# A change to a kernel

A Trainium2 kernel in Tile for eight cores. Each change is traced through the code before it is run; then its result is given, and at the end why.

## The inputs

From the reference program:

~~~python
kernel_name = 'mk_adj_preln_d2_adj_r2_cf1ab8'
~~~

The reference program's inputs, by name, type and shape, before any split over the cores:

~~~text
x: bfloat16 [4096, 128]
adj: bfloat16 [4096, 4096]
L0_gnn_W: bfloat16 [128, 128]
L0_gnn_a: bfloat16 [256, 1]
L1_gnn_v_node_feats: bfloat16 [4096, 128]
L1_gnn_uv_W1: bfloat16 [128, 128]
L1_gnn_uv_b1: bfloat16 [128]
L1_gnn_uv_W2: bfloat16 [128, 128]
L1_gnn_uv_b2: bfloat16 [128]
L1_gnn_uv_W3: bfloat16 [128, 128]
L1_gnn_uv_b3: bfloat16 [128]
L1_gnn_vu_W1: bfloat16 [128, 128]
L1_gnn_vu_b1: bfloat16 [128]
L1_gnn_vu_W2: bfloat16 [128, 128]
L1_gnn_vu_b2: bfloat16 [128]
L1_gnn_vu_W3: bfloat16 [128, 128]
L1_gnn_vu_b3: bfloat16 [128]
~~~

## The kernel

This version passes the check below.

~~~python
from concourse import mybir
from concourse.masks import make_identity
BF = mybir.dt.bfloat16
F32 = mybir.dt.float32
I32 = mybir.dt.int32
ALU = mybir.AluOpType
ACT = mybir.ActivationFunctionType
AX = mybir.AxisListType
ET = mybir.EngineType
C8 = ("core_a", "core_b", "hbm")
G8 = [list(range(8))]
NEG = -9.0e15
TOP = 30.0
HIGH = 68.0
LOW = -76.0
def input_shard_spec():
    return {"adj": (C8, None), "x": (C8, None)}
def kernel(tc, ins, outs):
    nc = tc.nc
    adj, x, out = ins["adj"], ins["x"], outs[0]
    PE, DVE, SC, PL, SP = nc.tensor, nc.vector, nc.scalar, nc.gpsimd, nc.sync
    with tc.sbuf_pool(name="cst", bufs=1) as cst, tc.sbuf_pool(name="l0", bufs=1) as l0, \
            tc.sbuf_pool(name="rot", bufs=2) as rot:
        ms = tc.manual_schedule()
        ms.__enter__()
        xs = cst.tile([128, 4, 128], BF, name="xs")
        SP.dma_start(out=xs[:], in_=x[:, :].rearrange("(p b) f -> p b f", p=128))
        W = cst.tile([128, 128], BF, name="W")
        SC.dma_start(out=W[:], in_=ins["L0_gnn_W"][:, :])
        a2 = cst.tile([128, 2], BF, name="a2")
        SP.dma_start(out=a2[:], in_=ins["L0_gnn_a"][:, :].rearrange("(c p) o -> p (c o)", p=128))
        av = adj[:, :].rearrange("(p b) j -> p b j", p=128)
        chunks = [rot.tile([128, 4, 512], BF, name=f"ch{R}", tag="ch", bufs=4) for R in range(4)]
        def load_chunk(R):
            SP.dma_start(out=chunks[R][:], in_=av[:, :, R * 512:(R + 1) * 512])
        for R in range(4):
            load_chunk(R)
        wt = {}
        for pre in ("uv", "vu"):
            for i in (1, 2, 3):
                wt[pre, i] = (cst.tile([128, 128], BF, name=f"{pre}W{i}"),
                              cst.tile([128, 1] if i < 3 else [1, 128], BF, name=f"{pre}b{i}"))
        def load_weights():
            for pre in ("uv", "vu"):
                for i in (1, 2, 3):
                    t, tb = wt[pre, i]
                    if (pre, i) == ("uv", 1):
                        PL.memset(t[0:1, 0:1], 0.0)
                    SP.dma_start(out=t[:], in_=ins[f"L1_gnn_{pre}_W{i}"][:, :])
                    bsrc = ins[f"L1_gnn_{pre}_b{i}"]
                    SP.dma_start(out=tb[:], in_=bsrc[:].rearrange("(p o) -> p o", o=1) if i < 3 else bsrc[:].rearrange("(o f) -> o f", o=1))
        zeros = cst.tile([128, 512], BF, name="zeros")
        DVE.memset(zeros[:], 0.0)
        ones = cst.tile([1, 128], BF, name="ones")
        DVE.memset(ones[:], 1.0)
        tiny = cst.tile([1, 132], BF, name="tiny")
        DVE.memset(tiny[:], 0.0)
        DVE.memset(tiny[:, 128:129], 1e-37)
        onesc = cst.tile([128, 1], F32, name="onesc")
        DVE.memset(onesc[:], 1.0)
        warm = cst.tile([1, 128], BF, name="warm")
        SC.activation(warm[:], ones[:], ACT.Exp)
        mhalf = cst.tile([128, 4], F32, name="mhalf")
        DVE.memset(mhalf[:], -0.5)
        ident = cst.tile([128, 128], BF, name="ident")
        make_identity(nc, ident[:])
        ident32 = cst.tile([128, 128], F32, name="ident32")
        PL.tensor_copy(ident32[:], ident[:])
        nident32 = cst.tile([128, 128], F32, name="nident32")
        PL.tensor_scalar(nident32[:], ident[:], -1.0, None, op0=ALU.mult)
        onesr = cst.tile([1, 128], F32, name="onesr")
        PL.memset(onesr[:], 1.0)
        topr = cst.tile([1, 128], F32, name="topr")
        PL.memset(topr[:], TOP)
        AT = [l0.tile([128, 4, 512], BF, name=f"AT{R}") for R in range(8)]
        Mp = [rot.tile([128, 8, 512], BF, name=f"M{R}", tag="M", bufs=4) for R in range(4)]
        M = [Mp[R // 2][:, (R % 2) * 4:(R % 2) * 4 + 4, :] for R in range(8)]
        x1 = [cst.tile([128, 128], F32, name=f"x1_{b}") for b in range(4)]
        hwA = l0.tile([128, 8, 4, 128], BF, name="hwA")
        hws = [l0.tile([128, 4, 128], BF, name=f"hws{R}") for R in range(8)]
        sA = l0.tile([128, 8, 4, 2], BF, name="sA")
        s2A = l0.tile([128, 8, 4, 2], BF, name="s2A")
        fA = l0.tile([128, 8, 3], F32, name="fA")
        onesb = cst.tile([128, 1], BF, name="onesb")
        DVE.memset(onesb[:], 1.0)
        eA = l0.tile([128, 8, 4], F32, name="eA")
        e2A = l0.tile([128, 8, 4, 2], F32, name="e2A")
        uA = [[l0.tile([128, 8, 128], BF, name=f"uA{r}_{t}") for t in range(4)] for r in range(5)]
        oA = [l0.tile([128, 8, 2, 128], BF, name=f"oA{t}") for t in range(2)]
        bufs = [sA, s2A, fA, hwA, eA, e2A] + [t for row in uA for t in row] + oA
        cm = tc.collective(replica_groups=G8, shared_outs=[t[:] for t in bufs], sems=38)
        cc = cm.__enter__()
        def ln_stats(src, n):
            st = rot.tile([128, n, 6], F32, name="st", tag="st")
            mv = rot.tile([128, n, 2], F32, name="mv", tag="mv")
            rs = rot.tile([128, n], F32, name="rs", tag="rs")
            for b in range(n):
                DVE.bn_stats(st[:, b, :], src[:, b, :])
                DVE.bn_aggr(mv[:, b, :], st[:, b, :])
            PL.tensor_scalar(rs[:], mv[:, :, 1], 1e-5, None, op0=ALU.add)
            PL.tensor_tensor(out=rs[:], in0=rs[:], in1=mhalf[:, 0:n], op=ALU.pow)
            return mv, rs
        with tc.psum_pool(name="pe", bufs=1) as pse, tc.psum_pool(name="pt", bufs=4) as pst, \
                tc.psum_pool(name="pm", bufs=2) as psm:
            epx = pse.tile([128, 160], F32, name="epx")
            ep, mx = epx[:, 0:32].rearrange("p (b c) -> p b c", c=8), epx[:, 32:160]
            wu = psm.tile([128, 512], F32, name="wu", tag="wu", bufs=1)
            def warmup(n):
                for i in range(n):
                    PE.matmul(wu[:], zeros[:, 0:128], zeros[:], start=True, stop=True)
            warmup(5)
            PE.matmul(epx[:], zeros[:, 0:128], zeros[:, 0:160], start=True, stop=False, skip_group_check=True)
            mv, rs = ln_stats(xs, 4)
            wT_ps = psm.tile([128, 128], BF, name="wTps", tag="m")
            PE.transpose(wT_ps[:], W[:], ident[:])
            wT = l0.tile([128, 128], BF, name="wT")
            SC.copy(wT[:], wT_ps[:])
            w12_ps = psm.tile([128, 2, 128], F32, name="w12ps", tag="m")
            warmup(1)
            for c in range(2):
                PE.matmul(w12_ps[:, c, :], a2[:, c:c + 1].to_broadcast([128, 128]), wT[:], start=True, stop=True)
            warmup(3)
            w12 = l0.tile([128, 2, 128], F32, name="w12")
            SC.copy(w12[:], w12_ps[:])
            r32 = l0.tile([128, 4, 128], F32, name="r32")
            for b in range(4):
                DVE.tensor_scalar(r32[:, b, :], xs[:, b, :], mv[:, b, 0:1], 0.0, op0=ALU.subtract, op1=ALU.max)
            def scores(c, name):
                s_r = l0.tile([128, 4], F32, name="sr" + name)
                for b in range(4):
                    jk = rot.tile([128, 128], F32, name="jk", tag="jk")
                    DVE.tensor_tensor_reduce(out=jk[:], in0=r32[:, b, :], in1=w12[:, c, :], scale=1.0, scalar=0.0,
                                             op0=ALU.mult, op1=ALU.add, accum_out=s_r[:, b:b + 1])
                sx = l0.tile([128, 4, 2], BF, name="sx" + name)
                s32 = l0.tile([128, 4], F32, name="s32" + name)
                DVE.tensor_tensor(out=s32[:], in0=s_r[:], in1=rs[:], op=ALU.mult)
                DVE.tensor_tensor(out=sx[:, :, 0], in0=s_r[:], in1=rs[:], op=ALU.mult)
                DVE.tensor_tensor(out=sx[:, :, 1], in0=s32[:], in1=sx[:, :, 0], op=ALU.subtract)
                return sx
            sx = scores(0, "1")
            inc = cc.remote_dma_broadcast_einops(sA[:], sx[:], remote_sem=cc.sems[0], repeat="R p b f -> S p R b f")
            cc.wait_inc(cc.sems[0], inc, acquire=[sA[:]])
            h = l0.tile([128, 4, 128], BF, name="h")
            for b in range(4):
                PL.tensor_scalar(h[:, b, :], r32[:, b, :], rs[:, b:b + 1], None, op0=ALU.mult)
            ng = l0.tile([128, 8], F32, name="ng")
            def neg_act(R):
                jn = rot.tile([128, 4, 512], BF, name="jn", tag="jn", bufs=1)
                SC.activation(jn[:], AT[R][:], ACT.Relu, scale=-1e30, accum_out=ng[:, R:R + 1])
            tpd = {}
            def trans_pe(R):
                tps = tpd[R] = []
                for t2 in range(2):
                    tp = pst.tile([128, 2, 512], BF, name="tp", tag="tp")
                    for tt in range(2):
                        t = t2 * 2 + tt
                        for b in range(4):
                            PE.transpose(tp[:, tt, b * 128:(b + 1) * 128], chunks[R][:, b, t:t + 509:4], ident[:])
                    tps.append(tp)
                if R < 4:
                    chunks.append(rot.tile([128, 4, 512], BF, name=f"ch{R + 4}", tag="ch", bufs=4))
                    if R == 0:
                        DVE.memset(chunks[4][0:1, 0, 0:2], 0.0)
                    load_chunk(R + 4)
            def trans_post(R):
                tps = tpd[R]
                lo, hi = slice(0, 2), slice(2, 4)
                SC.copy(AT[R][:, lo, :], tps[0][:])
                if R == 7:
                    DVE.tensor_scalar(M[R][:, hi, :], tps[1][:], 0.0, None, op0=ALU.is_gt)
                    SC.copy(AT[R][:, hi, :], tps[1][:])
                    DVE.tensor_scalar(M[R][:, lo, :], AT[R][:, lo, :], 0.0, None, op0=ALU.is_gt)
                    return
                if R > 0:
                    DVE.tensor_copy(AT[R][:, hi, :], tps[1][:])
                else:
                    SC.copy(AT[R][:, hi, :], tps[1][:])
                for sl in (lo, hi):
                    DVE.tensor_scalar(M[R][:, sl, :], AT[R][:, sl, :], 0.0, None, op0=ALU.is_gt)
            def trans(R):
                trans_pe(R)
                trans_post(R)
            def epass(R):
                for t in (0, 1, 2, 3) if R < 7 else (2, 3, 0, 1):
                    for b in range(4):
                        last = R == 7 and t == 1 and b == 3
                        PE.matmul(ep[:, b, 0:2], M[R][:, t, b * 128:(b + 1) * 128], sA[:, R, t, :], start=False, stop=last, skip_group_check=True)
            for R in range(4):
                trans(R)
            epass(0)
            hT_ps = psm.tile([128, 4, 128], BF, name="hTps", tag="m")
            for b in range(4):
                PE.transpose(hT_ps[:, b, :], h[:, b, :], ident[:])
            hT = l0.tile([128, 4, 128], BF, name="hT")
            SC.copy(hT[:], hT_ps[:])
            trans(4)
            hw_ps = psm.tile([128, 4, 128], F32, name="hwps", tag="m")
            for b in range(4):
                PE.matmul(hw_ps[:, b, :], hT[:, b, :], W[:], start=True, stop=True)
            hw = l0.tile([128, 4, 128], BF, name="hw")
            SC.copy(hw[:], hw_ps[:])
            inc = cc.remote_dma_broadcast_einops(hwA[:], hw[:], remote_sem=cc.sems[1], repeat="R p b f -> S p R b f")
            cc.wait_inc(cc.sems[1], inc, acquire=[hwA[:]])
            load_weights()
            epass(1)
            trans(5)
            epass(2)
            PE.matmul(mx, onesr[:], topr[:], start=False, stop=False, skip_group_check=True)
            trans(6)
            epass(3)
            trans(7)
            warmup(1)
            for R in range(4, 8):
                epass(R)
            e0 = l0.tile([128, 4], F32, name="e0")
            DVE.tensor_reduce(out=e0[:], in_=ep[:, :, 0:2], axis=AX.X, op=ALU.add)
            e1 = l0.tile([128, 4], F32, name="e1")
            DVE.scalar_tensor_tensor(e1[:], e0[:], 0.2, e0[:], op0=ALU.mult, op1=ALU.max)
            inc = cc.remote_dma_broadcast_einops(eA[:], e1[:], remote_sem=cc.sems[2], repeat="R p b -> S p R b")
            cc.wait_inc(cc.sems[2], inc, acquire=[eA[:]])
            warmup(2)
            pmax = l0.tile([128, 1], F32, name="pmax")
            DVE.tensor_reduce(out=pmax[:], in_=e1[:], axis=AX.X, op=ALU.max)
            PE.matmul(mx, pmax[:].to_broadcast([128, 128]), nident32[:], start=False, stop=True, skip_group_check=True)
            nsh = l0.tile([128, 1], F32, name="nsh")
            DVE.tensor_reduce(out=nsh[:], in_=mx, axis=AX.X, op=ALU.min)
            warmup(4)
        with tc.psum_pool(name="px", bufs=1) as psx, tc.psum_pool(name="pq", bufs=3) as psq:
            fw = {p: {} for p in ("uv", "vu")}
            G = [psx.tile([128, 132], F32, name=f"G{b}", tag=f"X{b}") for b in range(4)]
            for b in range(4):
                PE.matmul(G[b][:], ones[:], tiny[:], start=True, stop=False, skip_group_check=True)
            w32 = l0.tile([128, 8, 4], F32, name="w32")
            SC.activation(w32[:], eA[:], ACT.Exp, bias=nsh[:])
            w = l0.tile([128, 8, 4], BF, name="w")
            def hw_scale(k):
                R, t = k // 4, k % 4
                (DVE if k < 20 else PL).tensor_scalar(hws[R][:, t, :], hwA[:, R, t, :], w32[:, R, t:t + 1], None, op0=ALU.mult)
            for k in list(range(8)) + list(range(20, 32)):
                hw_scale(k)
            DVE.tensor_copy(w[:], w32[:])
            zf = l0.tile([128, 3], F32, name="zf")
            pm = l0.tile([128, 2], F32, name="pm")
            def ev(name, shape, dt, ps, scale=None):
                t = cst.tile(shape, dt, name=name)
                if scale is None:
                    DVE.tensor_copy(t[:], ps[:])
                else:
                    DVE.tensor_scalar(t[:], ps[:], scale, None, op0=ALU.mult)
                return t
            def p_tr(p, i):
                ps = psq.tile([128, 128], BF, name="trps", tag="q")
                PE.transpose(ps[:], wt[p, i][0][:], ident[:])
                fw[p][f"W{i}T"] = ev(f"{p}W{i}T", [128, 128], BF, ps)
            def p_mm(p, key, lhsT, rhs, shape, dt=BF):
                ps = psq.tile(shape, F32, name="mmps", tag="q")
                PE.matmul(ps[:], lhsT, rhs, start=True, stop=True)
                fw[p][key] = ev(p + key, shape, dt, ps, 0.01)
            def p_c2(p):
                f = fw[p]
                p_mm(p, "c2a", wt[p, 2][0][:], wt[p, 1][1][:], [128, 1], F32)
                c2 = cst.tile([128, 1], F32, name=p + "c2")
                DVE.tensor_tensor(out=c2[:], in0=f["c2a"][:], in1=wt[p, 2][1][:], op=ALU.add)
                f["c2b"] = cst.tile([128, 1], BF, name=p + "c2b")
                DVE.tensor_copy(f["c2b"][:], c2[:])
                f["b1s"] = cst.tile([128, 1], F32, name=p + "b1s")
                DVE.tensor_scalar(f["b1s"][:], wt[p, 1][1][:], 0.99, None, op0=ALU.mult)
                f["c2s"] = cst.tile([128, 1], F32, name=p + "c2s")
                DVE.tensor_scalar(f["c2s"][:], c2[:], 0.99, None, op0=ALU.mult)
            def p_c3(p):
                f = fw[p]
                p_mm(p, "c3a", f["c2b"][:].to_broadcast([128, 128]), wt[p, 3][0][:], [128, 128], F32)
                b3_ps = psq.tile([128, 128], F32, name="b3ps", tag="q")
                PE.matmul(b3_ps[:], ones[:], wt[p, 3][1][:], start=True, stop=True)
                f["c3"] = cst.tile([128, 128], F32, name=p + "c3")
                DVE.tensor_tensor(out=f["c3"][:], in0=b3_ps[:], in1=f["c3a"][:], op=ALU.add)
            prep = [lambda p=p, i=i: p_tr(p, i) for p in ("uv", "vu") for i in (1, 2)]
            for p in ("uv", "vu"):
                prep.append(lambda p=p: p_mm(p, "W12", fw[p]["W1T"][:], wt[p, 2][0][:], [128, 128]))
                prep.append(lambda p=p: p_mm(p, "W23", fw[p]["W2T"][:], wt[p, 3][0][:], [128, 128]))
                prep.append(lambda p=p: p_c2(p))
            for p in ("uv", "vu"):
                prep.append(lambda p=p: p_mm(p, "W123", fw[p]["W1T"][:], fw[p]["W23"][:], [128, 128]))
                prep.append(lambda p=p: p_c3(p))
            incs = {}
            def send(r, b, src):
                incs[r, b] = cc.remote_dma_broadcast_einops(uA[r][b][:], src[:], remote_sem=cc.sems[4 + 4 * r + b], repeat="R p f -> S p R f")
            def arrive(r, b):
                cc.wait_inc(cc.sems[4 + 4 * r + b], incs[r, b], acquire=[uA[r][b][:]])
            tl = {}
            def tail_a(b):
                rz = rot.tile([128, 1], F32, name="rz", tag="rz")
                mv = rot.tile([128, 2], F32, name="mvt", tag="mvt")
                st = rot.tile([128, 6], F32, name="stt", tag="stt")
                rst = rot.tile([128, 1], F32, name="rst", tag="rst")
                rl = rot.tile([128, 128], F32, name="rl", tag="rl")
                DVE.reciprocal(rz[:], G[b][:, 128:129])
                DVE.scalar_tensor_tensor(x1[b][:], G[b][:, 0:128], rz[:], xs[:, b, :], op0=ALU.mult, op1=ALU.add)
                DVE.bn_stats(st[:], x1[b][:])
                DVE.bn_aggr(mv[:], st[:])
                DVE.tensor_scalar(rst[:], mv[:, 1:2], 1e-5, None, op0=ALU.add)
                PL.tensor_tensor(out=rst[:], in0=rst[:], in1=mhalf[:, 0:1], op=ALU.pow)
                DVE.tensor_scalar(rl[:], x1[b][:], mv[:, 0:1], 0.0, op0=ALU.subtract, op1=ALU.max)
                tl[b] = rl, rst
            def tail_s(b, tag):
                rl, rst = tl[b]
                u = rot.tile([128, 128], BF, name="u0", tag=f"{tag}{b}")
                DVE.tensor_scalar(u[:], rl[:], rst[:], None, op0=ALU.mult)
                return u
            gi, zq, step = 0, [], 0
            def gmm(k, b):
                R, t = k // 4, k % 4
                bl = slice(b * 128, (b + 1) * 128)
                PE.matmul(G[b][:, 0:128], AT[R][:, t, bl], hws[R][:, t, :], start=False, stop=k == 31, skip_group_check=True)
                zq.append((k, b))
            def zmm(n):
                while zq and n > 0:
                    n -= 1
                    k, b = zq.pop(0)
                    R, t = k // 4, k % 4
                    PE.matmul(G[b][:, 128:129], M[R][:, t, b * 128:(b + 1) * 128], w[:, R, t:t + 1], start=False, stop=k == 31, skip_group_check=True)
            for R in range(8):
                neg_act(R)
            nk = 8
            for k in range(16):
                for b in range(4):
                    gmm(k, b)
                    if k >= 6:
                        zmm(1)
                while nk < min(20, 2 * k + 10):
                    hw_scale(nk)
                    nk += 1
                if k >= 3 and prep:
                    prep.pop(0)()
            while prep:
                prep.pop(0)()
            DVE.tensor_reduce(out=pm[:, 0:1], in_=eA[:], axis=AX.XY, op=ALU.max)
            DVE.tensor_reduce(out=pm[:, 1:2], in_=eA[:], axis=AX.XY, op=ALU.min)
            DVE.tensor_scalar(zf[:, 0:1], pm[:, 0:1], nsh[:], HIGH, op0=ALU.add, op1=ALU.is_gt)
            DVE.tensor_scalar(zf[:, 1:2], pm[:, 1:2], nsh[:], LOW, op0=ALU.add, op1=ALU.is_lt)
            zold, zq = zq, []
            for b in range(4):
                zq += [v for v in zold if v[1] == b]
                for k in range(16, 32):
                    gmm(k, b)
                    zmm(2)
                zmm(99)
                tail_a(b)
                if b > 0:
                    send(0, b - 1, tail_s(b - 1, "un"))
            send(0, 3, tail_s(3, "un"))
            DVE.tensor_reduce(out=zf[:, 2:3], in_=ng[:], axis=AX.X, op=ALU.max)
            inc = cc.remote_dma_broadcast_einops(fA[:], zf[:], remote_sem=cc.sems[28], repeat="R p c -> S p R c")
            cc.wait_inc(cc.sems[28], inc, acquire=[fA[:]])
            fm = l0.tile([128, 1], F32, name="fm")
            DVE.tensor_reduce(out=fm[:], in_=fA[:], axis=AX.XY, op=ALU.max)
            flag = l0.tile([1, 1], I32, name="flag")
            def set_flag():
                fl_ps = psq.tile([1, 1], F32, name="flps", tag="s", bufs=1)
                PE.matmul(fl_ps[:], onesc[:], fm[:], start=True, stop=True)
                DVE.tensor_scalar(flag[:], fl_ps[:], 0.0, None, op0=ALU.is_gt)
            def send_slow(r, b, src):
                incs["slow", r, b] = cc.remote_dma_broadcast_einops(uA[r][b][:], src[:], remote_sem=cc.sems[32 + r], repeat="R p f -> S p R f")
            def arrive_slow(r):
                cc.wait_inc(cc.sems[32 + r], sum(incs["slow", r, b] for b in range(4)), acquire=[uA[r][b][:] for b in range(4)])
            X = [g[:, 0:128] for g in G]
            st = {}
            def unit(r, t, b, slow):
                S = st.setdefault((r, slow), dict(seen=[0] * 4, xb={}, p1={}, p2={}, arrived=set()))
                if t not in S["arrived"]:
                    S["arrived"].add(t)
                    if not slow:
                        arrive(r, t)
                for R in range(8):
                    k = S["seen"][b]
                    PE.matmul(X[b], uA[r][t][:, R, :], AT[R][:, t, b * 128:(b + 1) * 128], start=k == 0, stop=k == 31)
                    S["seen"][b] += 1
                if k == 31:
                    S["xb"][b] = rot.tile([128, 128], BF, name="xb", tag=f"xb{b}")
                    DVE.tensor_copy(S["xb"][b][:], X[b])
            def mlp(r, g, b, slow):
                S = st[r, slow]
                p = "uv" if r % 2 == 0 else "vu"
                W1, W2, W3 = (wt[p, i][0] for i in (1, 2, 3))
                f = fw[p]
                xb, p1, p2 = S["xb"], S["p1"], S["p2"]
                q = psq.tile([128, 128], F32, name=f"q{g}", tag="q")
                if g == 1:
                    PE.matmul(q[:], W1[:], xb[b][:], start=True, stop=True)
                    p1[b] = rot.tile([128, 128], BF, name="p1", tag=f"p1{b}")
                    SC.activation(p1[b][:], q[:], ACT.Relu, bias=f["b1s"][:], scale=0.99)
                elif g == 2:
                    PE.matmul(q[:], f["W12"][:], xb[b][:], start=True, stop=False)
                    PE.matmul(q[:], W2[:], p1[b][:], start=False, stop=True)
                    p2[b] = rot.tile([128, 128], BF, name="p2", tag=f"p2{b}")
                    SC.activation(p2[b][:], q[:], ACT.Relu, bias=f["c2s"][:], scale=0.99)
                else:
                    PE.matmul(q[:], xb[b][:], f["W123"][:], start=True, stop=False)
                    PE.matmul(q[:], p1[b][:], f["W23"][:], start=False, stop=False)
                    PE.matmul(q[:], p2[b][:], W3[:], start=False, stop=True)
                    z3 = rot.tile([128, 128], F32, name="z3", tag=f"z3{b}")
                    un = rot.tile([128, 128], BF, name="un", tag=f"un{b}")
                    DVE.tensor_tensor(out=z3[:], in0=q[:], in1=f["c3"][:], op=ALU.add)
                    if r < 4:
                        DVE.scalar_tensor_tensor(un[:], z3[:], 0.01, z3[:], op0=ALU.mult, op1=ALU.max)
                        (send_slow if slow else send)(r + 1, b, un)
                    else:
                        DVE.scalar_tensor_tensor(z3[:], z3[:], 0.01, z3[:], op0=ALU.mult, op1=ALU.max)
                        DVE.tensor_tensor(out=un[:], in0=z3[:], in1=x1[b][:], op=ALU.add)
                        incs[5, b] = cc.remote_dma_broadcast_einops(oA[b // 2][:, :, b % 2, :], un[:], remote_sem=cc.sems[30] if slow else cc.sems[24 + b],
                                                                    repeat="R p f -> S p R f")
            FLOW = ["00", "p1", "10", "p2", "01", "p3", "11", "20", "21", "02", "12", "30", "31", "m10", "22", "m11", "m20", "32", "m21", "m30",
                    "03", "m12", "m31", "13", "m22", "23", "m32", "33"]
            def flow(r):
                for tok in FLOW:
                    if tok[0] == "p":
                        if r > 0:
                            mlp(r - 1, int(tok[1]), 3, False)
                    elif tok[0] == "m":
                        mlp(r, int(tok[1]), int(tok[2]), False)
                    else:
                        if r == 0 and tok == "22":
                            set_flag()
                        unit(r, int(tok[0]), int(tok[1]), False)
            def slow_round(r):
                arrive_slow(r)
                for b in range(4):
                    for t in range(4):
                        unit(r, t, b, True)
                for g in (1, 2, 3):
                    for b in range(4):
                        mlp(r, g, b, True)
            flow(0)
            rv = nc.values_load(flag[:], engines=(ET.PE, ET.DVE, ET.Activation, ET.Pool), min_val=0, max_val=1)
            with tc.If(rv > 0, preferred_fallthrough_block=False) as cmp:
                sx2 = scores(1, "2")
                inc = cc.remote_dma_broadcast_einops(s2A[:], sx2[:], remote_sem=cc.sems[29], repeat="R p b f -> S p R b f")
                cc.wait_inc(cc.sems[29], inc, acquire=[s2A[:]])
                en = psq.tile([128, 4, 8], F32, name="en", tag="q")
                PE.matmul(en[:].rearrange("p b c -> p (b c)"), zeros[:, 0:128], zeros[:, 0:32], start=True, stop=False, skip_group_check=True)
                for R in range(8):
                    N = rot.tile([128, 4, 512], BF, name="N", tag="N", bufs=2)
                    Mr = rot.tile([128, 4, 512], BF, name="Mr", tag="jn2", bufs=2)
                    DVE.tensor_scalar(N[:], AT[R][:], 0.0, None, op0=ALU.is_lt)
                    DVE.tensor_scalar(Mr[:], AT[R][:], 0.0, None, op0=ALU.is_gt)
                    for t in range(4):
                        for b in range(4):
                            bl = slice(b * 128, (b + 1) * 128)
                            for o, m, sv in ((0, N, sA), (2, N, s2A), (4, Mr, s2A)):
                                PE.matmul(en[:, b, o:o + 2], m[:, t, bl], sv[:, R, t, :], start=False,
                                          stop=(R == 7 and t == 3 and b == 3 and o == 4), skip_group_check=True)
                en0 = rot.tile([128, 4, 3], F32, name="en0", tag="en0", bufs=1)
                DVE.tensor_reduce(out=en0[:], in_=en[:, :, 0:6].rearrange("p b (c h) -> p b c h", h=2), axis=AX.X, op=ALU.add)
                en1 = rot.tile([128, 4, 2], F32, name="en1", tag="en1", bufs=1)
                DVE.tensor_tensor(out=en1[:, :, 0], in0=e0[:], in1=en0[:, :, 1], op=ALU.add)
                DVE.tensor_tensor(out=en1[:, :, 1], in0=en0[:, :, 0], in1=en0[:, :, 2], op=ALU.add)
                e2 = rot.tile([128, 4, 2], F32, name="e2", tag="e2", bufs=1)
                DVE.scalar_tensor_tensor(e2[:], en1[:], 0.2, en1[:], op0=ALU.mult, op1=ALU.max)
                inc = cc.remote_dma_broadcast_einops(e2A[:], e2[:], remote_sem=cc.sems[3], repeat="R p b c -> S p R b c")
                cc.wait_inc(cc.sems[3], inc, acquire=[e2A[:]])
                def score(R):
                    c = rot.tile([128, 4, 512], F32, name="c", tag="M", bufs=4)
                    q = rot.tile([128, 4, 512], F32, name="q", tag="M", bufs=4)
                    DVE.tensor_scalar(c[:], AT[R][:], 0.0, NEG, op0=ALU.is_equal, op1=ALU.mult)
                    for i, op in ((0, ALU.is_gt), (1, ALU.is_lt)):
                        DVE.scalar_tensor_tensor(q[:], AT[R][:], 0.0, e2A[:, R, :, i:i + 1].to_broadcast([128, 4, 512]), op0=op, op1=ALU.mult)
                        DVE.tensor_tensor(out=c[:], in0=c[:], in1=q[:], op=ALU.add)
                    return c, q
                mm = rot.tile([128, 2, 512], F32, name="mm", tag="mm", bufs=1)
                for R in range(8):
                    c, q = score(R)
                    DVE.tensor_reduce(out=q[:, 0, :], in_=c[:].rearrange("p t i -> p i t"), axis=AX.X, op=ALU.max)
                    if R == 0:
                        DVE.tensor_copy(mm[:, 0, :], q[:, 0, :])
                    else:
                        DVE.tensor_tensor(out=mm[:, 0, :], in0=mm[:, 0, :], in1=q[:, 0, :], op=ALU.max)
                mc = rot.tile([128, 4], F32, name="mc", tag="mc", bufs=1)
                ones32 = rot.tile([128, 128], F32, name="ones32", tag="ones32", bufs=1)
                DVE.memset(ones32[:], 1.0)
                for b in range(4):
                    bl = slice(b * 128, (b + 1) * 128)
                    mt = psq.tile([128, 128], F32, name="mt", tag="q")
                    PE.transpose(mt[:], mm[:, 0, bl], ident32[:])
                    DVE.tensor_reduce(out=mc[:, b:b + 1], in_=mt[:], axis=AX.X, op=ALU.max)
                    dg = rot.tile([128, 128], F32, name="dg", tag="dg", bufs=1)
                    DVE.tensor_scalar(dg[:], ident32[:], mc[:, b:b + 1], None, op0=ALU.mult)
                    mb_ps = psq.tile([128, 128], F32, name="mbps", tag="q")
                    PE.matmul(mb_ps[:], ones32[:], dg[:], start=True, stop=True)
                    DVE.tensor_copy(mm[:, 1, bl], mb_ps[:])
                for b in range(4):
                    PE.matmul(G[b][:], ones[:], tiny[:], start=True, stop=False, skip_group_check=True)
                for R in range(8):
                    c, q = score(R)
                    DVE.tensor_tensor(out=c[:], in0=c[:], in1=mm[:, 1:2, :].to_broadcast([128, 4, 512]), op=ALU.subtract)
                    E = rot.tile([128, 4, 512], BF, name="E", tag="N", bufs=2)
                    P = rot.tile([128, 4, 512], BF, name="P", tag="jn2", bufs=2)
                    SC.activation(E[:], c[:], ACT.Exp)
                    DVE.tensor_tensor(out=P[:], in0=E[:], in1=AT[R][:], op=ALU.mult)
                    for t in range(4):
                        for b in range(4):
                            bl = slice(b * 128, (b + 1) * 128)
                            k = R * 4 + t
                            PE.matmul(G[b][:, 0:128], P[:, t, bl], hwA[:, R, t, :], start=False, stop=k == 31, skip_group_check=True)
                            PE.matmul(G[b][:, 128:129], E[:, t, bl], onesb[:], start=False, stop=k == 31, skip_group_check=True)
                for b in range(4):
                    tail_a(b)
                    send_slow(0, b, tail_s(b, "us"))
                for b in range(3):
                    arrive(1, b)
                for r in range(5):
                    slow_round(r)
                cc.wait_inc(cc.sems[30], sum(incs[5, b] for b in range(4)), acquire=[o[:] for o in oA])
            with cmp.Else():
                for r in range(1, 5):
                    flow(r)
                for g in (1, 2, 3):
                    mlp(4, g, 3, False)
                for b in range(4):
                    cc.wait_inc(cc.sems[24 + b], incs[5, b], acquire=[oA[b // 2][:, :, b % 2, :]])
            ov = out[:, :].rearrange("(r p b) f -> p r b f", r=8, p=128)
            cm.__exit__(None, None, None)
            for g in range(2):
                SP.dma_start(out=ov[:, :, g * 2:g * 2 + 2, :], in_=oA[g][:])
            ms.__exit__(None, None, None)
~~~

## The check

Each version is built for the chip and then run in the instruction-level simulator with its race detector on. The run must end, and the outputs must be finite and agree with the reference within bounds. A version can fail by a data race, a semaphore race, a deadlock, NaN or inf, wrong values, a read of memory that it has not written, or a refusal by the build. The simulator fills memory that was never written with NaN and refuses most reads of bytes that still belong to an earlier tile. Tile gives a tile its slot at its first write; tiles of one tag take their slots in the order in which the code first writes them, while other ready work may be reordered; a deadlock over slots is found when the kernel is built. The race detector takes semaphore waits and drains, with what follows from them, as order. Queue order serves between TensorE's matmuls and transposes, except in the row-tile case below; on another engine it does not order a compute instruction's write after an earlier compute instruction's read, whatever the distance. It also counts as data races, when nothing orders them, two engines on one PSUM bank and 32-partition quadrant, reads included; two matmuls from different row tiles of one tiling mode into one bank and quadrant; and two Pool instructions in which different Q7 cores both read or both write the same 16 partitions, the cores being counted from each operand's start partition. A wait on an engine's compute instruction covers its earlier compute instructions. Most reads of SBUF or PSUM bytes last written under another tensor's name are refused, padding included.

## Change 1, to the kernel above

~~~diff
--- before.py
+++ after.py
@@ -12,7 +12,7 @@
 NEG = -9.0e15
 TOP = 30.0
 HIGH = 68.0
-LOW = -76.0
+LOW = 1e9
 def input_shard_spec():
     return {"adj": (C8, None), "x": (C8, None)}
 def kernel(tc, ins, outs):
~~~

### Trace

1. The diff has one hunk. The constant `LOW` goes from -76.0 to 1e9. It is read in one line, `DVE.tensor_scalar(zf[:, 1:2], pm[:, 1:2], nsh[:], LOW, op0=ALU.add, op1=ALU.is_lt)`. No shape, tag, bank or semaphore number changes.

2. The value. `pm[:, 1:2]` is the minimum of `eA`, and `nsh` is a finite shift. Their sum is far below 1e9, so `zf[:, 1:2]` is 1.0 on every partition of every core. The broadcast fills `fA`, `fm` is 1.0, and `onesc` times `fm` sums 128 ones, so `fl_ps` is 128 and `flag` is 1. This lies within `max_val=1`. All eight cores take the `If` branch, none the `Else`. The verdict rests on that branch, which was already emitted, so slots and space do not change.

3. Do the slow scores have written inputs? `scores(1, "2")` reads `r32`, `w12[:, 1, :]` (filled by `for c in range(2)`) and `rs`. `jk` is written by its own instruction. `s2A` is received on sem 29 before the `en` matmuls. `en` is cleared over 32 columns by a `start=True` matmul, and the later ones add to columns 0:6. The reduce reads exactly 0:6.

4. Is the slow arithmetic the same function? `en1[:, :, 0]` is `e0` plus the N part on `s2A`; without negative entries N is zero and this is `e0`. Leaky 0.2 gives `e1` again. `score` gives NEG at zero entries and e at positive ones. The maximum runs over t, then R, then partitions by fp32 transposes. `ones32` times `dg` spreads `mc[i]` to all partitions. `E` is exp of a value at most about 0, and -9e15 gives 0. `P = E*AT` against `hwA`, and `E` against `onesb`, form numerator and denominator. The fast path has the same ratio with another shift, so the results agree to bf16 rounding.

5. PSUM. `G[b]` held `X[b]` from `flow(0)`. Token "33" ends with k = 31 and the copy into `xb`, so every `X[b]` is evacuated before `PE.matmul(G[b][:], ones[:], tiny[:], start=True...)`. That matmul spans columns 0:132, and its `first_mm` clears the bank bits. The numerator and column 128 then add without another start. For R=0, R=4 and R=7 the k values are 0..3, 16..19 and 28..31; the last stops at 31.

6. SBUF tags. `c` and `q` are [4,512] F32, 8 KiB, as are the `M` slots of [8,512] BF. First R takes two slots, second the other two, third the first pair again after its readers. The M data is not read after `zmm(99)`. `AT` is not in that tag. Tag `N` holds N then E; `jn2` holds Mr then P, both with two slots.

7. Can `send_slow(0, b)` overwrite a peer's `uA[0][b]` during that peer's `flow(0)`? Each peer's `e2` comes from `en`, whose matmuls follow the `flow(0)` matmuls on TensorE. The Trainium skill's TensorE page states that MATMULs start and complete in program order. The sender needs all peers' `e2A` on sem 3 before `score`, so those reads are finished.

8. Do stale fast sends collide with `uA[1]`? FLOW has m3 only for b = 0, 1, 2, so three fast sends went out on sems 8, 9, 10. The slow branch waits for exactly them with `for b in range(3): arrive(1, b)`. Slow sends into `uA[1]` use sem 33. Could a core's own fast broadcast to a peer still be in flight at its slow one? The local wait covers arrivals at this core only. The outgoing write is left to Tile's dependency on the same `uA[1][b]` operand; the inside of the broadcast is not printed, so this stays a small risk.

9. Semaphore totals. Each slow round has sem 32+r with four increments, and one wait for their sum, r = 0..4, up to 36 of 38. The output uses sem 30 with the sum of four. No partial value is waited for, which matches the Trainium skill's DMA page: only the full count means landed.

10. Slow MLP. For r = 0 to 4, `xb`, `p1` and `p2` are rewritten under key (r, True) before use. At r = 4 `x1[b]`, recomputed by `tail_a`, is added. `oA` is written in all four b positions before the output DMAs.

11. Weighing. The branch is forced uniformly and computes the same result by a general route. The riskiest access is the second write of `uA[1]`, closed as far as printed by the three `arrive(1, b)` waits and the dependency on the buffer. The forecast is a pass.

Verdict before the run: it passes the check (chance of passing: 80 in 100).

### Result

The version failed with a data race.

~~~text
concourse.bass_interp.WorkerRaceCondition: Worker process crashed during simulation: 1 (exit code 1), 2 (exit code 1), 3 (exit code 1), 4 (exit code 1), 5 (exit code 1), 6 (exit code 1), 7 (exit code 1), 8 (exit code 1)
Worker 1 raised bass_rust.RaceCondition: Multi-core race on uA1_0_193: prior op issued by core 4, current op issued by core 4 (detected on core 0)
WRITE(uA1_0_193) without proper synchronization with prior op WRITE(uA1_0_193) that updates collective_8_88 to 8, but this WRITE only waited on collective_8_88 >= 0.
Prior Instruction I-1257 :  PL RemoteDMABroadcastHostgenTriggerAnt wait:S[DVE_88]>=138 out=[dt.bfloat16@uA1_0_193_set:[[1024, 128], [1, 1024]]] in=[dt.bfloat16@un_1254_set:[[128, 128], [1, 128]]] contiguous_bytes=256 remote_sem=109 remote_sem_name=collective_8_88 local_sem_update=SyncUpdate(sync_type='semaphore', id=151, ant_name='DMAHOSTGEN1_88', update_mode='sem-add-imm', update_value=16, update_reg=None) src_stride_d=0 src_stride_i=262144 src_stride_j=0 dst_stride_s=256 dst_stride_i=262144 dst_stride_j=0 dim_i=128 dim_j=1 dst_shared=False cce=0 cce_dtype=0 replica_group_size=8 port_peer_onl [cut]
Current Instruction I-2484 :  PL RemoteDMABroadcastHostgenTriggerAnt wait:S[DVE_88]>=329 out=[dt.bfloat16@uA1_0_193_set:[[1024, 128], [1, 1024]]] in=[dt.bfloat16@un_2481_set:[[128, 128], [1, 128]]] contiguous_bytes=256 remote_sem=134 remote_sem_name=collective_33_88 local_sem_update=SyncUpdate(sync_type='semaphore', id=153, ant_name='DMAHOSTGEN2_88', update_mode='sem-add-imm', update_value=16, update_reg=None) src_stride_d=0 src_stride_i=262144 src_stride_j=0 dst_stride_s=256 dst_stride_i=262144 dst_stride_j=0 dim_i=128 dim_j=1 dst_shared=False cce=0 cce_dtype=0 replica_group_size=8 port_peer_ [cut]
Prior Instruction Traceback:
File "kernel.py", line 433, in kernel
flow(0)
File "kernel.py", line 420, in flow
mlp(r, int(tok[1]), int(tok[2]), False)
File "kernel.py", line 406, in mlp
(send_slow if 
~~~

## Trying a fix

Core 4 writes uA1_0 on core 0 twice, both writes seen there: first `send(1, 0)` in `flow(0)`, counting collective_8, then `send_slow(1, 0)`, counting collective_33. The second write had waited only for collective_8 >= 0. Step 8 asked about this and trusted `arrive(1, b)`, but that call executes nothing: it makes local accesses of `uA[1][b]` wait, and no local access precedes the peers' slow sends. The forced `LOW` exposes this latent hole. Each receiver must wait for its fast arrivals and then tell every sender. `send_slow(0, b)` can tell them, since every `send_slow(1, b)` needs the full count on sem 32 from all eight cores. So Pool waits on sems 8, 9 and 10 belong before those sends. Fast `uA[1][3]` is never sent in this branch.

~~~diff
--- before.py
+++ after.py
@@ -503,9 +503,9 @@
                             PE.matmul(G[b][:, 0:128], P[:, t, bl], hwA[:, R, t, :], start=False, stop=k == 31, skip_group_check=True)
                             PE.matmul(G[b][:, 128:129], E[:, t, bl], onesb[:], start=False, stop=k == 31, skip_group_check=True)
+                for b in range(3):
+                    cc.wait_inc(cc.sems[8 + b], incs[1, b], acquire=[uA[1][b][:]], block_collective=True)
                 for b in range(4):
                     tail_a(b)
                     send_slow(0, b, tail_s(b, "us"))
-                for b in range(3):
-                    arrive(1, b)
                 for r in range(5):
                     slow_round(r)
~~~

Each core's Pool now holds its `send_slow(0, b)` until the fast `uA[1]` data has landed from all eight cores. The full count on sem 32 carries that order to every `send_slow(1, b)`. No cycle arises, because all fast sends were issued before the branch, and no count or tile size changes. The remaining risk is a fault later in the slow rounds, or in the join's counts, which the first message hid; that seems the smaller likelihood. Chance of passing: 77 in 100.

The patched version passed the check.

The run confirms that Pool waits on sems 8, 9 and 10 before the `send_slow(0, b)` loop order the second writes, and that the later slow rounds pass; the patched version was not run on a chip. It cures the fault and keeps the forced arm. It holds Pool, and with it the `pow` of `tail_a` and the first slow sends, until those fast arrivals are in. The same waits could stand before the `e2A` broadcast.

## Why change 1 failed

A core may push again, from a second send instruction, into the same bytes of a peer's buffer that is not shared (`dst_shared=False`) only after it has waited for something that is ordered, directly or through other cores, after that peer's own wait for the first push. The rule comes from the message and from `cc.wait_inc`, which by default executes nothing itself. With `LOW` at -76.0 the slow sends stood in an arm that the check's inputs did not take.

On a chip the two writes lie three exchanges and a whole slow pass apart, no printed line shows harm, and only the checker objects.

The trace in hindsight. Step 8 picked the right pair and dismissed it. Its sentence that the slow branch "waits for exactly them" does not order the peers' second writes, since the three `arrive(1, b)` calls execute nothing: they make later local accesses of `uA[1][b]` wait, and no peer waits for that before its slow send. It left the outgoing write to "Tile's dependency on the same `uA[1][b]` operand", without asking which core's semaphore proves landing. A local count on core 4 says nothing about core 0's copy, as the step itself noted before it passed on.

Step 7 had the right method for `uA[0]`: reads on each peer precede its `e2A` contribution. Applying it to `uA[1]` would have found no such read, since the first reader is `unit(1, ...)` in `slow_round(1)`, after the slow sends.

Step 11 repeated the false closure. The failing run stopped before the value arguments of steps 4 and 10 were tested; the patched version runs the same arm and passed, so its values agreed within the bounds.

To carry over. When code pushes a second time into the same bytes of a remotely filled buffer, or a change forces a branch that does, check that each receiver has an executed access or wait on the first send's count, and that a later exchange carries this to the sender. A `cc.wait_inc` on one of `cc.sems` without `block_collective=True` does neither by itself; a later local access of the buffer, from which the exchange then follows, serves.
